# A change to a kernel

A Trainium2 kernel in raw Bass. Each change is traced through the code before it is run; then its result is given, and at the end why.

## The inputs

From the reference program:

~~~python
kernel_name = 'mk_adj_resnorm_d2_adj_r2_41788c'
_drawn_inputs = setup_inputs
def setup_inputs(seed: int=0):
    np.random.seed(seed)
    _w = jnp.asarray
    def _rec_inputs():
        import jax
        import jax.numpy as jnp
        _gk = jax.random.key(seed)
        x = -0.0002928 + 1 * jax.random.normal(jax.random.fold_in(_gk, 1), (2048, 256), jnp.float32)
        _a = jax.random.bernoulli(jax.random.fold_in(_gk, 2), 0.00195312, (2048, 2048))
        _a = jnp.logical_or(_a, jnp.swapaxes(_a, -1, -2))
        _a = jnp.logical_or(_a, jnp.eye(2048, dtype=bool))
        _af = _a.astype(jnp.float32)
        _af = _af * jax.random.uniform(jax.random.fold_in(_gk, 3), (2048, 2048), jnp.float32, 0.05, 5.41998)
        adj = _af
        return (x, adj)
    x, adj = _rec_inputs()
    def _L0_gnn_setup():
        import jax, jax.numpy as jnp
        import numpy as np
        N = 4096
        D = 256
        EPS = 1e-12
        key = jax.random.key(seed)
        k1, k2 = jax.random.split(key)
        cur = jax.random.normal(k1, (N, D), dtype=jnp.float32)
        incidence_m = jax.random.normal(k2, (N, N), dtype=jnp.float32)
        return {'cur': cur, 'incidence_m': incidence_m}
    _L0_gnn_all = _L0_gnn_setup()
    _L0_gnn_in = {k: v for k, v in _L0_gnn_all.items() if k in ()}
    del _L0_gnn_all
    def _L1_gnn_setup():
        import jax, jax.numpy as jnp
        import numpy as np
        N = 4096
        D = 256
        key = jax.random.key(seed)
        ks = jax.random.split(key, 6)
        s = 1.0 / np.sqrt(D)
        return {'x': jax.random.normal(ks[0], (N, D), jnp.float32), 'spatial_encoding': jax.random.normal(ks[1], (N, N), jnp.float32), 'edge_encoding': jax.random.normal(ks[2], (N, N), jnp.float32), 'Wq': jax.random.normal(ks[3], (D, D), jnp.float32) * s, 'bq': jnp.zeros((D,), jnp.float32), 'Wk': jax.random.normal(ks[4], (D, D), jnp.float32) * s, 'bk': jnp.zeros((D,), jnp.float32), 'Wv': jax.random.normal(ks[5], (D, D), jnp.float32) * s, 'bv': jnp.zeros((D,), jnp.float32)}
    _L1_gnn_all = _L1_gnn_setup()
    _L1_gnn_in = {k: v for k, v in _L1_gnn_all.items() if k in ('Wq', 'bq', 'Wk', 'bk', 'Wv', 'bv')}
    del _L1_gnn_all
    return {'x': x, 'adj': adj, 'L1_gnn_Wq': _L1_gnn_in['Wq'], 'L1_gnn_bq': _L1_gnn_in['bq'], 'L1_gnn_Wk': _L1_gnn_in['Wk'], 'L1_gnn_bk': _L1_gnn_in['bk'], 'L1_gnn_Wv': _L1_gnn_in['Wv'], 'L1_gnn_bv': _L1_gnn_in['bv']}
def setup_inputs(seed=0):
    import zlib
    import numpy as np
    out = dict(_drawn_inputs(seed))
    spreads = {'L1_gnn_bq': (0.0, 0.332), 'L1_gnn_bk': (0.0, 0.8), 'L1_gnn_bv': (0.0, 0.1)}
    factors = {}
    for name, (base, spread) in spreads.items():
        noise = np.random.default_rng([zlib.crc32(name.encode()), seed]).standard_normal(out[name].shape)
        drawn = base * np.exp(spread * noise) if base else spread * noise
        out[name] = jnp.asarray(drawn.astype(out[name].dtype))
    for name, factor in factors.items():
        out[name] = (out[name] * factor).astype(out[name].dtype)
    return out
~~~

## The kernel

This version passes the check below. Parts that the changes do not touch are left out, as marked.

~~~python
from contextlib import ExitStack
import numpy as np
import concourse.bass as bass
from concourse import mybir
F32 = mybir.dt.float32
F16 = mybir.dt.float16
BF16 = mybir.dt.bfloat16
ALU = mybir.AluOpType
ACT = mybir.ActivationFunctionType
AX = mybir.AxisListType
P = 128
LANES = 4
BANK = LANES * P
# ... lines 14 to 19 left out
def gnn_layers(nc, x, adj, wq, wk, wv_t, bq, bk, bv, out):
    N, D = x.shape
    NT = N // P
    KD = D // P
    NG = N // BANK
    HALF = N // 2
    RING = 4
# ... lines 27 to 29 left out
    with ExitStack() as ctx:
        def sb(name, shape, dt=F32):
            return ctx.enter_context(nc.sbuf_tensor(name, shape, dt))
        def ps(name, shape, dt=F32):
            return ctx.enter_context(nc.psum_tensor(name, shape, dt))
        def sem(name):
            return ctx.enter_context(nc.semaphore(name))
        ident = sb("ident", [P, P])
        ones = sb("ones", [P, P])
        minus_half = sb("minus_half", [P, 1])
        xs = sb("xs", [P, NT, D])
        x_split = sb("x_split", [P, NT, 2 * D], F16)
        wq_s = sb("wq_s", [P, KD, D])
        wk_s = sb("wk_s", [P, KD, D])
        wv_s = sb("wv_s", [P, KD, D])
        bq_s = sb("bq_s", [P, KD])
        bk_s = sb("bk_s", [P, KD])
        bv_s = sb("bv_s", [P, D])
        bq_wide = sb("bq_wide", [P, KD, P])
        g_hi = sb("g_hi", [P, KD, D], F16)
        g_lo = sb("g_lo", [P, KD, D], F16)
        y_bias = sb("y_bias", [P, KD])
        wv_u = sb("wv_u", [P, KD, D + 2])
        wv_hi = sb("wv_hi", [P, KD, D + 2], F16)
        wv_lo = sb("wv_lo", [P, KD, D + 2], F16)
        c_bias = sb("c_bias", [P, 1])
        adj_s = sb("adj_s", [P, RING, N])
        score = adj_s[:, RING - 2, :]
# ... lines 58 to 68 stand in the diff
        deg_parts = sb("deg_parts", [P, 2])
        deg_r = sb("deg_r", [P, NT])
        z = sb("z", [P, D])
# ... lines 72 to 75 left out
        x1_t = [sb(f"x1_t{i}", [P, D]) for i in range(2)]
        xt_hi = sb("xt_hi", [P, KD, N], F16)
        xt_lo = sb("xt_lo", [P, KD, N], F16)
        v_split = sb("v_split", [P, NT, 2 * D], F16)
        c_row = sb("c_row", [P, NT])
        y_t = sb("y_t", [P, KD, N])
        yt_hi = [sb(f"yt_hi{i}", [P, KD, P], F16) for i in range(2)]
        yt_lo = [sb(f"yt_lo{i}", [P, KD, P], F16) for i in range(2)]
        chunk_max = sb("chunk_max", [P, NG])
# ... lines 85 to 87 left out
        den = sb("den", [P, 1])
        den_r = sb("den_r", [P, NT])
# ... lines 90 to 100 stand in the diff
        w_loaded = sem("w_loaded")
        const_ready = sem("const_ready")
        ident_ready = sem("ident_ready")
        x_hi_done = sem("x_hi_done")
        x_split_done = sem("x_split_done")
# ... lines 106 to 108 left out
        g_split_done = sem("g_split_done")
# ... lines 110 to 112 left out
        sign_done = sem("sign_done")
        mask0_done = sem("mask0_done")
        count_done = sem("count_done")
        head_floor = sem("head_floor")
# ... lines 117 to 130 stand in the diff
        z_done = sem("z_done")
        stats_done = sem("stats_done")
# ... lines 133 to 139 left out
        xt_lo_done = sem("xt_lo_done")
# ... lines 141 to 144 left out
        y_kept = sem("y_kept")
        y_hi_done = sem("y_hi_done")
        y_lo_done = sem("y_lo_done")
        qk_done = sem("qk_done")
# ... lines 149 to 152 left out
        exp_done = sem("exp_done")
        den_r_done = sem("den_r_done")
        out_ready = sem("out_ready")
        out_stored = [sem(f"out_stored{i}") for i in range(2)]
        adj_rows = adj.rearrange("(t p) n -> t p n", p=P)
        out_rows = out.rearrange("(t p) d -> t p d", p=P)
        x_rows = x.rearrange("(t p) d -> p t d", p=P)
        XT = NT // NG
        def dma_count(n, b):
            return (n + 2 - b) * 8
        def wait_apart(eng, settled, *awaited):
            for reg, _, value in awaited:
                eng.reg_mov(reg, value)
            eng.wait_ge(settled, 1)
            for reg, semaphore, _ in awaited:
                eng.wait_ge(semaphore, reg)
# ... lines 169 to 233 stand in the diff
            pool_value = pool.alloc_register("pool_value")
            nc.gpsimd.memset(minus_half[:, :], -0.5).then_inc(const_ready, 1)
            nc.gpsimd.memset(ones[:, :], 1.0).then_inc(const_ready, 1)
            nc.gpsimd.memset(ident[:, :], 0.0).then_inc(const_ready, 1)
            pool.wait_ge(const_ready, 3)
            nc.gpsimd.affine_select(out=ident[:, :], in_=ident[:, :], compare_op=ALU.not_equal, fill=1.0,
                                    base=0, pattern=[[-1, P]], channel_multiplier=1).then_inc(ident_ready, 1)
            def head_norm(n, b):
                wait_apart(pool, const_ready, (pool_value, count_done, n + 1))
                nc.gpsimd.tensor_scalar(head_r[:, b:b + 1], count[:, b:b + 1], HEAD_EPS ** 2, None,
                                        ALU.max).then_inc(head_floor, 1)
                pool.wait_ge(head_floor, n + 1)
                nc.gpsimd.tensor_tensor(head_r[:, b:b + 1], head_r[:, b:b + 1], minus_half[:, :],
                                        ALU.pow).then_inc(head_done, 1)
# ... lines 248 to 250 left out
                                        ALU.pow).then_inc(rstd_done, 1)
            def keep_x1(t, b):
# ... lines 253 to 267 stand in the diff
            with pool.Fori(0, NT) as t:
                row_rstd(t + NT)
        @block.tensor
        def _(pe):
            def weights():
                pe.wait_ge(w_loaded, 16 * 6)
                pe.wait_ge(bq_wide_done, KD)
                for m in range(KD):
                    for k in range(KD):
                        nc.tensor.matmul(ps_w[:, m * D:(m + 1) * D], wq_s[:, k, m * P:(m + 1) * P],
                                         wk_s[:, k, :], start=(k == 0), stop=(k == KD - 1))
                for m in range(KD):
                    for k in range(KD):
                        nc.tensor.matmul(ps_b[:, m:m + 1], wk_s[:, k, m * P:(m + 1) * P], bq_s[:, k:k + 1],
                                         start=(k == 0), stop=(k == KD - 1))
                for m in range(KD):
                    for k in range(KD):
                        nc.tensor.matmul(ps_b[:, KD + m:KD + m + 1], wq_s[:, k, m * P:(m + 1) * P],
                                         bk_s[:, k:k + 1], start=(k == 0), stop=(k == KD - 1))
                for k in range(KD):
# ... lines 288 to 314 stand in the diff
                last.then_inc(xt_done, 1)
            def v_y_product(t, first=False):
                pe.wait_ge(xt_lo_done, t + 1)
                if not first:
                    pe.wait_ge(v_lo_done, t)
                xh = [xt_hi[:, k, bass.ts(t, P)] for k in range(KD)]
                xl = [xt_lo[:, k, bass.ts(t, P)] for k in range(KD)]
                for k in range(KD):
                    for a, (left, right) in enumerate(((xh, wv_hi), (xh, wv_lo), (xl, wv_hi))):
# ... lines 324 to 331 stand in the diff
                        for a, (left, right) in enumerate(((g_hi, xh), (g_hi, xl), (g_lo, xh))):
# ... lines 333 to 362 stand in the diff
                if not first:
                    pe.wait_ge(score_done, t * NG + (c + 1 - NG))
                cs = slice(c * BANK, (c + 1) * BANK)
                for k in range(KD):
                    for a, (left, right) in enumerate(((yt_hi[b], xt_hi), (yt_hi[b], xt_lo), (yt_lo[b], xt_hi))):
# ... lines 368 to 393 stand in the diff
                ts = slice(g * XT, (g + 1) * XT)
                act.dma_start(xs[:, ts, :], x_rows[:, ts, :]).then_inc(x_loaded[g], 16)
# ... lines 396 to 398 left out
            for name, src in ((wq_s, wq), (wk_s, wk), (wv_s, wv_t)):
                act.dma_start(name[:, :, :], src.rearrange("(k p) d -> p k d", p=P)).then_inc(w_loaded, 16)
            def sign_tile(n, b):
                act.wait_ge(adj_loaded[b], dma_count(n, b))
                if not isinstance(n, int) or n >= 2:
                    act.wait_ge(count_done, n)
                nc.scalar.activation(sign[:, :], adj_s[:, bass.ds(n % RING, 1), :], ACT.Sign).then_inc(sign_done, 1)
            def mask_tile(n, b):
                act.wait_ge(inc_done, n)
# ... lines 408 to 417 stand in the diff
                                     ps_xt[:, 0:KD * P].rearrange("p (k n) -> p k n", k=KD),
                                     ACT.Copy, scale=X_SCALE).then_inc(xt_hi_done, 1)
            def v_y_tile(t):
                act.wait_ge(v_done, t + 1)
                nc.scalar.activation(c_row[:, bass.ds(t, 1)], ps_v[:, D:D + 1], ACT.Identity,
                                     scale=2 * DEG_SCALE / (X_SCALE * W_SCALE), bias=c_bias[:, :])
                nc.scalar.activation(v_split[:, bass.ds(t, 1), 0:D], ps_v[:, 0:D], ACT.Copy,
                                     scale=1.0 / (X_SCALE * W_SCALE)).then_inc(v_hi_done, 1)
                act.wait_ge(y_done, t + 1)
                for m in range(KD):
# ... lines 428 to 463 stand in the diff
                                     scale=W_SCALE).then_inc(g_hi_done, 1)
# ... lines 465 to 526 stand in the diff
                nc.vector.scalar_tensor_tensor(out=z[:, :], in0=ps_o[b][:, 0:D], scalar=scale,
                                               in1=base, op0=ALU.mult, op1=ALU.add).then_inc(z_done, 1)
                dve.wait_ge(z_done, n + 1)
# ... lines 530 to 534 left out
            def normalise(n, dst, done):
                dve.wait_ge(rstd_done, n + 1)
                nc.vector.tensor_scalar(dst, z[:, :], mv[:, 0:1], rstd[:, :], ALU.subtract,
                                        ALU.mult).then_inc(done, 1)
            def edge(t, b):
                dve.wait_ge(deg_r_done, t + 1)
                if not isinstance(t, int) or t > 0:
                    dve.wait_ge(x1_done, t)
                residual(t, xs[:, bass.ds(t, 1), :], b, deg_r[:, bass.ds(t, 1)])
            def x1_tile(t, b, reuse=True):
                if reuse:
                    dve.wait_ge(xt_done, t - 1)
                    dve.wait_ge(x1_kept, t - 1)
                normalise(t, x1_t[b][:, :], x1_done)
            def xt_lo_tile(t):
                dve.wait_ge(xt_hi_done, t + 1)
                nc.vector.scalar_tensor_tensor(out=xt_lo[:, :, bass.ts(t, P)],
                                               in0=ps_xt[:, 0:KD * P].rearrange("p (k n) -> p k n", k=KD),
                                               scalar=X_SCALE, in1=xt_hi[:, :, bass.ts(t, P)],
                                               op0=ALU.mult, op1=ALU.subtract).then_inc(xt_lo_done, 1)
            def v_lo_tile(t):
                dve.wait_ge(v_hi_done, t + 1)
                nc.vector.scalar_tensor_tensor(out=v_split[:, bass.ds(t, 1), D:2 * D], in0=ps_v[:, 0:D],
# ... lines 558 to 574 stand in the diff
            dve.wait_ge(adj_loaded[0], 16)
            nc.vector.tensor_scalar(mask[:, HALF:N], adj_s[:, 0, HALF:N], 0.0, 0.0, ALU.is_gt, ALU.add,
                                    accum_out=deg_parts[:, 1:2]).then_inc(mask0_done, 1)
# ... lines 578 to 587 stand in the diff
            dve.wait_ge(head_done, 1)
# ... lines 589 to 613 stand in the diff
                nc.vector.tensor_scalar(bq_wide[:, k, :], ones[:, :], bq_s[:, k:k + 1], None,
# ... lines 615 to 622 stand in the diff
                                    ALU.mult).then_inc(w_bias_done, 1)
            for k in range(KD):
                nc.vector.tensor_scalar(wv_u[:, k, D:D + 2], ps_b[:, KD + k:KD + k + 1].to_broadcast([P, 2]),
                                        W_SCALE, None, ALU.mult).then_inc(wv_u_done, 1)
            dve.wait_ge(g_hi_done, KD)
            for m in range(KD):
                nc.vector.scalar_tensor_tensor(out=g_lo[:, m, :], in0=ps_w[:, m * D:(m + 1) * D], scalar=W_SCALE,
                                               in1=g_hi[:, m, :], op0=ALU.mult,
# ... lines 631 to 644 stand in the diff
                    if not isinstance(t, int) or t > 0:
                        dve.wait_ge(exp_done, t)
                wait_apart(dve, x_split_done, (dve_value, qk_done, t * NG + c + 1))
                cs = slice(c * BANK, (c + 1) * BANK)
                nc.vector.tensor_tensor_reduce(score[:, cs], ps_s[c][:, :], adj_s[:, b, cs], 1.0, -3.0e38,
                                               ALU.add, ALU.max, chunk_max[:, c:c + 1]).then_inc(score_done, 1)
            def softmax_bias(t):
                dve.wait_ge(score_done, t * NG + NG)
                nc.vector.tensor_reduce(row_max[:, :], chunk_max[:, :], AX.X, ALU.max).then_inc(row_max_done, 1)
                dve.wait_ge(row_max_done, t + 1)
                nc.vector.scalar_tensor_tensor(out=top[:, :], in0=row_max[:, :], scalar=2.0,
                                               in1=c_row[:, bass.ds(t, 1)], op0=ALU.mult,
                                               op1=ALU.add).then_inc(top_done, 1)
# ... lines 658 to 667 stand in the diff
                    dve.wait_ge(out_ready, t)
                else:
                    dve.wait_ge(x1_done, NT)
                residual(t + NT, xs[:, bass.ds(t, 1), :], b, den_r[:, bass.ds(t, 1)])
            def out_tile(t, b, reuse=True):
                if reuse:
                    dve.wait_ge(out_stored[b], dma_count(t - 2, b))
                normalise(t + NT, out_t[b][:, :], out_ready)
            def y_lo_tile(t, b):
# ... lines 677 to 697 stand in the diff
            score_chunk(0, 0, 0)
# ... lines 699 to 720 stand in the diff
    def blocks(b):
# ... lines 722 to 739 left out
~~~

## The check

Each version is built for the chip and then run in the instruction-level simulator with its race detector on. The run must end, and the outputs must be finite and agree with the reference within bounds. A version can fail by a data race, a semaphore race, a deadlock, NaN or inf, wrong values, a read of memory that it has not written, or a refusal by the build. The simulator fills memory that was never written with NaN and refuses most reads of bytes that still belong to an earlier tile.

## Change 1, to the kernel above

~~~diff
--- before.py
+++ after.py
@@ -58,11 +58,9 @@
         prob = adj_s[:, RING - 1, :]
         sign = sb("sign", [P, N], BF16)
         mask = sb("mask", [P, N], BF16)
-        inc = sb("inc", [P, N])
+        inc = [sb(f"inc{i}", [P, N]) for i in range(2)]
         count = sb("count", [P, 2])
         head_r = sb("head_r", [P, 2])
-        row_hi = [sb(f"row_hi{i}", [P, N], F16) for i in range(2)]
-        row_lo = [sb(f"row_lo{i}", [P, N], F16) for i in range(2)]
         t_hi = [sb(f"t_hi{i}", [P, NT, P], F16) for i in range(2)]
         t_lo = [sb(f"t_lo{i}", [P, NT, P], F16) for i in range(2)]
         deg = sb("deg", [P, 1])
@@ -90,11 +88,10 @@
         out_t = [sb(f"out_t{i}", [P, D]) for i in range(2)]
         ps_o = [ps(f"ps_o{i}", [P, BANK]) for i in range(2)]
         ps_s = [ps(f"ps_s{i}", [P, BANK]) for i in range(NG)]
-        ps_xt = ps("ps_xt", [P, BANK])
-        ps_v = ps("ps_v", [P, BANK])
-        ps_y = ps_s[NG - 1]
-        ps_w = ps_s[0]
-        ps_b = ps_s[1]
+        ps_t = [ps(f"ps_t{i}", [P, BANK]) for i in range(2)]
+        ps_xt, ps_v = ps_t
+        ps_y = ps_xt
+        ps_w, ps_b = ps_t
         adj_loaded = [sem(f"adj_loaded{i}") for i in range(2)]
         adj_half_loaded = sem("adj_half_loaded")
         x_loaded = [sem(f"x_loaded{i}") for i in range(NG)]
@@ -117,14 +114,9 @@
         head_done = sem("head_done")
         inc0_done = sem("inc0_done")
         inc_done = sem("inc_done")
-        hi0_done = sem("hi0_done")
+        trans_done = sem("trans_done")
         hi_done = sem("hi_done")
-        lo0_done = sem("lo0_done")
         lo_done = sem("lo_done")
-        hi0_turned = sem("hi0_turned")
-        lo0_turned = sem("lo0_turned")
-        hi_turned = [sem(f"hi_turned{i}") for i in range(2)]
-        lo_turned = [sem(f"lo_turned{i}") for i in range(2)]
         prod_done = sem("prod_done")
         deg_done = sem("deg_done")
         deg_r_done = sem("deg_r_done")
@@ -169,65 +161,40 @@
         block = ctx.enter_context(nc.Block())
         @block.sync
         def _(sp):
-            sp_value = sp.alloc_register("sp_value")
-            sp_value2 = sp.alloc_register("sp_value2")
-            def load_adj1(n, b):
+            def load_adj1(n, slot):
                 if not isinstance(n, int) or n >= RING:
-                    sp.wait_ge(inc_done, n - (RING - 1))
-                if not isinstance(n, int) or n >= 2:
-                    sp.wait_ge(adj_loaded[b], dma_count(n - 2, b))
-                sp.dma_start(adj_s[:, bass.ds(n % RING, 1), :], adj_rows[n, :, :]).then_inc(adj_loaded[b], 16)
+                    sp.wait_ge(count_done, n - 1)
+                sp.dma_start(adj_s[:, slot, :], adj_rows[n, :, :]).then_inc(adj_loaded[slot % 2], 16)
             def load_adj2(t, b, first=False):
                 if first:
-                    sp.wait_ge(inc_done, NT - RING + t + 1)
+                    sp.wait_ge(count_done, NT + t - 1)
                 else:
                     sp.wait_ge(score_done, (t - 1) * NG)
                 sp.dma_start(adj_s[:, b, :], adj_rows[t, :, :]).then_inc(adj_loaded[b], 16)
-            def turn(n, b, first=False):
-                free = [] if first else [(sp_value2, prod_done, n - 1)]
-                wait_apart(sp, adj_loaded[0], (sp_value, hi_done, n + 1), *free)
-                sp.dma_start_transpose(t_hi[b][:, :, :], row_hi[b][:, :]).then_inc(hi_turned[b], 16)
-                wait_apart(sp, adj_loaded[0], (sp_value, lo_done, n + 1))
-                sp.dma_start_transpose(t_lo[b][:, :, :], row_lo[b][:, :]).then_inc(lo_turned[b], 16)
             def store_out(t, b):
                 sp.wait_ge(out_ready, t + 1)
                 sp.dma_start(out_rows[t, :, :], out_t[b][:, :]).then_inc(out_stored[b], 16)
             sp.dma_start(adj_s[:, 0, 0:HALF], adj_rows[0, :, 0:HALF]).then_inc(adj_half_loaded, 16)
             sp.dma_start(adj_s[:, 0, HALF:N], adj_rows[0, :, HALF:N]).then_inc(adj_loaded[0], 16)
             load_adj1(1, 1)
-            load_adj1(2, 0)
-            load_adj1(3, 1)
-            for h in range(2):
-                hs = slice(h * HALF, (h + 1) * HALF)
-                ts = slice(h * NT // 2, (h + 1) * NT // 2)
-                sp.wait_ge(hi0_done, h + 1)
-                sp.dma_start_transpose(t_hi[0][:, ts, :], row_hi[0][:, hs]).then_inc(
-                    hi_turned[0] if h else hi0_turned, 16)
-                sp.wait_ge(lo0_done, h + 1)
-                sp.dma_start_transpose(t_lo[0][:, ts, :], row_lo[0][:, hs]).then_inc(
-                    lo_turned[0] if h else lo0_turned, 16)
-            turn(1, 1, first=True)
-            with sp.Fori(2, NT - 3, 2) as n:
-                for b in range(2):
-                    load_adj1(n + b + 2, b)
-                    turn(n + b, b)
+            sp.wait_ge(adj_loaded[0], 16)
+            load_adj1(2, 2)
+            sp.wait_ge(adj_loaded[1], 16)
+            load_adj1(3, 3)
+            with sp.Fori(RING, NT - RING + 1, RING) as n:
+                for slot in range(RING):
+                    load_adj1(n + slot, slot)
             for b in range(2):
                 load_adj2(b, b, first=True)
-                turn(NT - 2 + b, b)
-            turn(NT, 0)
             load_adj2(2, 0)
-            turn(NT + 1, 1)
             load_adj2(3, 1)
             with sp.Fori(2, NT - 3, 2) as t:
                 for b in range(2):
-                    turn(t + b + NT, b)
                     load_adj2(t + b + 2, b)
                     store_out(t + b - 2, b)
+            for t in range(NT - 4, NT):
+                store_out(t, t % 2)
             for b in range(2):
-                turn(2 * NT - 2 + b, b)
-                store_out(NT - 4 + b, b)
-            for b in range(2):
-                store_out(NT - 2 + b, b)
                 sp.wait_ge(out_stored[b], 16 * (NT // 2))
         @block.gpsimd
         def _(pool):
@@ -253,15 +220,16 @@
                 pool.wait_ge(x1_done, t + 1)
                 nc.gpsimd.tensor_tensor(xs[:, bass.ds(t, 1), :], x1_t[b][:, :], bv_s[:, :],
                                         ALU.add).then_inc(x1_kept, 1)
-            for n in range(4):
+            for n in range(3):
                 head_norm(n, n % 2)
             pool.wait_ge(w_loaded, 16 * 6)
             pool.wait_ge(x_split_done, NG)
             with pool.Fori(0, NT - 5, 2) as t:
                 for b in range(2):
+                    head_norm(t + b + 3, 1 - b)
                     row_rstd(t + b)
-                    head_norm(t + b + 4, b)
                     keep_x1(t + b, b)
+            head_norm(NT - 1, 1)
             for t in range(NT - 4, NT):
                 row_rstd(t)
                 keep_x1(t, t % 2)
@@ -288,27 +256,24 @@
                     last = nc.tensor.matmul(ps_b[:, 2 * KD:2 * KD + 1], bq_wide[:, k, :], bk_s[:, k:k + 1],
                                             start=(k == 0), stop=(k == KD - 1))
                 last.then_inc(g_done, 1)
-            def hi_part(b, right, js):
-                for j in js:
-                    for c in range(2):
-                        nc.tensor.matmul(ps_o[b][:, 0:D], t_hi[b][:, j, :], right[:, j, c * D:(c + 1) * D],
-                                         start=(j == 0 and c == 0), stop=False)
-            def lo_part(b, right, js):
-                for j in js:
-                    last = nc.tensor.matmul(ps_o[b][:, 0:D], t_lo[b][:, j, :], right[:, j, 0:D],
-                                            start=False, stop=(j == NT - 1))
-                return last
-            def product(n, b, right, free=True):
-                if free:
-                    pe.wait_ge(z_done, n - 1)
-                pe.wait_ge(hi_turned[b], dma_count(n, b))
-                hi_part(b, right, range(NT))
-                pe.wait_ge(lo_turned[b], dma_count(n, b))
-                lo_part(b, right, range(NT)).then_inc(prod_done, 1)
+            def transpose_group(src, g, bank):
+                for i in range(LANES):
+                    c = (g * LANES + i) * P
+                    last = nc.tensor.transpose(bank[:, i * P:(i + 1) * P], src[:, c:c + P], ident[:, :])
+                last.then_inc(trans_done, 1)
+            def product_group(b, g, right):
+                for j in range(g * LANES, (g + 1) * LANES):
+                    for a, (left, c) in enumerate(((t_hi[b], 0), (t_hi[b], D), (t_lo[b], 0))):
+                        last = nc.tensor.matmul(ps_o[b][:, 0:D], left[:, j, :], right[:, j, c:c + D],
+                                                start=(j == 0 and a == 0), stop=(j == NT - 1 and a == 2))
+                if g == NG - 1:
+                    last.then_inc(prod_done, 1)
             def x1_transpose(t, b, first=False):
                 pe.wait_ge(x1_done, t + 1)
-                if not first:
-                    pe.wait_ge(xt_lo_done, t)
+                if first:
+                    pe.wait_ge(g_split_done, KD)
+                else:
+                    pe.wait_ge(y_kept, t * KD)
                 for k in range(KD):
                     last = nc.tensor.transpose(ps_xt[:, k * P:(k + 1) * P], x1_t[b][:, k * P:(k + 1) * P],
                                                ident[:, :])
@@ -324,8 +289,6 @@
                         last = nc.tensor.matmul(ps_v[:, 0:D + 2], left[k], right[:, k, :],
                                                 start=(k == 0 and a == 0), stop=(k == KD - 1 and a == 2))
                 last.then_inc(v_done, 1)
-                if not first:
-                    pe.wait_ge(y_kept, t * KD)
                 for m in range(KD):
                     gs = slice(m * P, (m + 1) * P)
                     for k in range(KD):
@@ -333,30 +296,43 @@
                             last = nc.tensor.matmul(ps_y[:, gs], left[:, k, gs], right[k],
                                                     start=(k == 0 and a == 0), stop=(k == KD - 1 and a == 2))
                 last.then_inc(y_done, 1)
-            def layer1_step(s, b, z=True, vy=True, free=True):
-                product(s, b, x_split, free)
-                if z:
-                    x1_transpose(s - 1, 1 - b, first=not vy)
-                if vy:
-                    v_y_product(s - 2, first=(vy == "first"))
+            def layer1_step(t, b, trans=True, prod=True, vy=True, xt=True, first=False):
+                for g in range(NG):
+                    if trans:
+                        if g == 0:
+                            pe.wait_ge(inc_done, t + 1)
+                        if not first:
+                            pe.wait_ge(lo_done, t * NG + (g + 1 - NG))
+                        transpose_group(inc[b], g, ps_s[g])
+                    if prod:
+                        if g == 0 and xt:
+                            pe.wait_ge(z_done, t - 1)
+                        pe.wait_ge(lo_done, t * NG + (g + 1 - NG))
+                        product_group(1 - b, g, x_split)
+                    if g == 0 and vy:
+                        v_y_product(t - 3, first=(vy == "first"))
+                if xt:
+                    x1_transpose(t - 2, b, first=(vy is False))
+            pe.wait_ge(ident_ready, 1)
+            for g in range(NG):
+                if g % 2 == 0:
+                    pe.wait_ge(inc0_done, g // 2 + 1)
+                transpose_group(inc[0], g, ps_s[g])
+            for g in range(NG):
+                pe.wait_ge(x_split_done, g + 1)
+                pe.wait_ge(lo_done, g + 1)
+                product_group(0, g, x_split)
+            pe.wait_ge(inc_done, 2)
+            for g in range(NG):
+                transpose_group(inc[1], g, ps_s[g])
             weights()
-            for h in range(2):
-                js = range(h * NT // 2, (h + 1) * NT // 2)
-                pe.wait_ge(x_split_done, (h + 1) * NG // 2)
-                pe.wait_ge(hi_turned[0] if h else hi0_turned, 16)
-                hi_part(0, x_split, js)
-                pe.wait_ge(lo_turned[0] if h else lo0_turned, 16)
-                last = lo_part(0, x_split, js)
-            last.then_inc(prod_done, 1)
-            pe.wait_ge(ident_ready, 1)
-            layer1_step(1, 1, vy=False, free=False)
+            layer1_step(2, 0, vy=False)
             pe.wait_ge(wv_hi_done, 2)
-            pe.wait_ge(g_split_done, KD)
-            layer1_step(2, 0, vy="first")
-            layer1_step(3, 1)
-            with pe.Fori(4, NT - 1, 2) as s:
+            layer1_step(3, 1, vy="first")
+            with pe.Fori(4, NT - 1, 2) as t:
                 for b in range(2):
-                    layer1_step(s + b, b)
+                    layer1_step(t + b, b)
+            layer1_step(NT, 0, trans=False)
             def qk_chunk(t, b, c, first):
                 if c == 0:
                     pe.wait_ge(y_lo_done, t + 1)
@@ -368,26 +344,33 @@
                         last = nc.tensor.matmul(ps_s[c][:, :], left[:, k, :], right[:, k, cs],
                                                 start=(k == 0 and a == 0), stop=(k == KD - 1 and a == 2))
                 last.then_inc(qk_done, 1)
-            def layer2_step(t, b, qk=True, pv=True):
-                if qk:
-                    for c in range(NG):
-                        qk_chunk(t, b, c, first=not pv and t == 0)
-                if pv:
-                    product(t + (NT - 2), b, v_split)
+            def layer2_step(t, b, qk=True, first=False):
+                for c in range(NG):
+                    if qk:
+                        qk_chunk(t, b, c, first=False)
+                    if c == 0:
+                        pe.wait_ge(exp_done, t)
+                    if not (first and c < 2):
+                        pe.wait_ge(lo_done, (t + (NT - 1)) * NG + (c - 1))
+                    transpose_group(prob, c, ps_t[c % 2])
+                pe.wait_ge(z_done, t + (NT - 2))
+                for g in range(NG):
+                    pe.wait_ge(lo_done, (t + (NT - 1)) * NG + g + 1)
+                    product_group(1 - b, g, v_split)
             v_y_product(NT - 2)
+            pe.wait_ge(lo_done, NT * NG)
             for c in range(NG - 1):
                 qk_chunk(0, 0, c, first=True)
             x1_transpose(NT - 1, 1)
             v_y_product(NT - 1)
+            qk_chunk(0, 0, NG - 1, first=True)
             pe.wait_ge(y_kept, NT * KD)
-            qk_chunk(0, 0, NG - 1, first=True)
-            layer2_step(1, 1, pv=False)
             pe.wait_ge(v_lo_done, NT)
+            layer2_step(1, 1, first=True)
             with pe.Fori(2, NT - 1, 2) as t:
                 for b in range(2):
                     layer2_step(t + b, b)
-            for t in range(NT, NT + 2):
-                layer2_step(t, t % 2, qk=False)
+            layer2_step(NT, 0, qk=False)
         @block.scalar
         def _(act):
             for g in range(NG):
@@ -408,10 +391,9 @@
                 act.wait_ge(sign_done, n)
                 nc.scalar.activation(mask[:, :], sign[:, :], ACT.Relu,
                                      accum_out=count[:, b:b + 1]).then_inc(count_done, 1)
-            def hi_tile(n, b, src, reuse=True):
-                if reuse:
-                    act.wait_ge(hi_turned[b], dma_count(n - 2, b))
-                nc.scalar.copy(row_hi[b][:, :], src).then_inc(hi_done, 1)
+            def hi_group(n, b, g, bank):
+                act.wait_ge(trans_done, n + 1)
+                nc.scalar.copy(t_hi[b][:, g * LANES:(g + 1) * LANES, :], bank[:, :]).then_inc(hi_done, 1)
             def xt_hi_tile(t):
                 act.wait_ge(xt_done, t + 1)
                 nc.scalar.activation(xt_hi[:, :, bass.ts(t, P)],
@@ -428,36 +410,36 @@
                     nc.scalar.activation(y_t[:, m, bass.ts(t, P)], ps_y[:, m * P:(m + 1) * P], ACT.Identity,
                                          scale=Y_SCALE / (X_SCALE * W_SCALE),
                                          bias=y_bias[:, m:m + 1]).then_inc(y_kept, 1)
-            def layer1_step(s, b, inc_ahead=True, mask_ahead=True, xt=True, vy=True):
+            def x_hi_part(g):
+                ts = slice(g * XT, (g + 1) * XT)
+                act.wait_ge(x_loaded[g], 16)
+                nc.scalar.copy(x_split[:, ts, 0:D], xs[:, ts, :]).then_inc(x_hi_done, 1)
+            def layer1_step(t, b, trans=True, ahead=True, xt=True, reuse=True):
                 if xt:
-                    xt_hi_tile(s - 2)
-                if vy:
-                    v_y_tile(s - 3)
-                if mask_ahead:
-                    sign_tile(s + 3, 1 - b)
-                if inc_ahead:
-                    act.wait_ge(inc_done, s + 3)
-                    hi_tile(s + 2, b, inc[:, :])
-                if mask_ahead:
-                    mask_tile(s + 3, 1 - b)
-            for h in range(2):
-                hs = slice(h * HALF, (h + 1) * HALF)
-                act.wait_ge(inc0_done, h + 1)
-                nc.scalar.copy(row_hi[0][:, hs], inc[:, hs]).then_inc(hi0_done, 1)
-            act.wait_ge(hi0_done, 2)
-            act.sem_inc(hi_done, 1)
+                    xt_hi_tile(t - 3)
+                if trans and reuse:
+                    act.wait_ge(prod_done, t - 1)
+                for g in range(NG):
+                    if trans:
+                        hi_group(t * NG + g, b, g, ps_s[g])
+                    if g == 0 and xt:
+                        v_y_tile(t - 3)
+                    if g == 1 and ahead:
+                        sign_tile(t + 2, b)
+                    if g == 2 and ahead:
+                        mask_tile(t + 2, b)
+            x_hi_part(0)
+            x_hi_part(1)
             sign_tile(1, 1)
-            act.wait_ge(inc_done, 1)
-            act.wait_ge(sign_done, 1)
-            nc.scalar.activation(mask[:, :], sign[:, :], ACT.Relu, accum_out=count[:, 1:2]).then_inc(count_done, 1)
+            for g in range(NG):
+                hi_group(g, 0, g, ps_s[g])
+                if g == 1:
+                    mask_tile(1, 1)
+                    x_hi_part(2)
+            x_hi_part(3)
             sign_tile(2, 0)
-            act.wait_ge(inc_done, 2)
-            hi_tile(1, 1, inc[:, :], reuse=False)
             mask_tile(2, 0)
-            sign_tile(3, 1)
-            act.wait_ge(inc_done, 3)
-            hi_tile(2, 0, inc[:, :])
-            mask_tile(3, 1)
+            layer1_step(1, 1, xt=False, reuse=False)
             act.wait_ge(g_done, 1)
             for m in range(KD):
                 nc.scalar.activation(g_hi[:, m, :], ps_w[:, m * D:(m + 1) * D], ACT.Copy,
@@ -465,62 +447,61 @@
             act.wait_ge(wv_u_done, 2 * KD)
             nc.scalar.copy(wv_hi[:, :, :], wv_u[:, :, :]).then_inc(wv_hi_done, 1)
             act.wait_ge(w_bias_done, 2)
-            layer1_step(1, 1, xt=False, vy=False)
-            layer1_step(2, 0, vy=False)
+            layer1_step(2, 0, xt=False)
             layer1_step(3, 1)
-            with act.Fori(4, NT - 5, 2) as s:
+            with act.Fori(4, NT - 3, 2) as t:
                 for b in range(2):
-                    layer1_step(s + b, b)
-            layer1_step(NT - 4, 0)
-            layer1_step(NT - 3, 1, mask_ahead=False)
-            layer1_step(NT - 2, 0, inc_ahead=False, mask_ahead=False)
-            layer1_step(NT - 1, 1, inc_ahead=False, mask_ahead=False)
-            layer1_step(NT, 0, inc_ahead=False, mask_ahead=False)
+                    layer1_step(t + b, b)
+            layer1_step(NT - 2, 0, ahead=False)
+            layer1_step(NT - 1, 1, ahead=False)
+            layer1_step(NT, 0, trans=False, ahead=False)
             def y_hi_tile(t, b):
                 nc.scalar.copy(yt_hi[b][:, :, :], y_t[:, :, bass.ts(t, P)]).then_inc(y_hi_done, 1)
-            def layer2_step(t, b, first=False, y=True):
+            def layer2_step(t, b, pv=True, y=True):
+                if y:
+                    act.wait_ge(qk_done, t * NG)
+                    y_hi_tile(t + 1, 1 - b)
+                if pv:
+                    for g in range(NG):
+                        hi_group((t + (NT - 1)) * NG + g, 1 - b, g, ps_t[g % 2])
+                    act.wait_ge(den_r_done, t)
                 act.wait_ge(bias_done, t + 1)
-                if not first:
-                    act.wait_ge(den_r_done, t)
-                    act.wait_ge(lo_done, t + NT)
                 nc.scalar.activation(prob, score, ACT.Exp, scale=2.0, bias=exp_bias[:, :],
                                      accum_out=den[:, :]).then_inc(exp_done, 1)
-                act.wait_ge(exp_done, t + 1)
-                hi_tile(t + NT, b, prob)
-                if y:
-                    if not first:
-                        act.wait_ge(qk_done, t * NG)
-                    y_hi_tile(t + 1, 1 - b)
             act.wait_ge(y_kept, 2 * KD)
             y_hi_tile(0, 0)
             y_hi_tile(1, 1)
+            xt_hi_tile(NT - 2)
             v_y_tile(NT - 2)
             xt_hi_tile(NT - 1)
             v_y_tile(NT - 1)
             act.wait_ge(y_kept, NT * KD)
-            layer2_step(0, 0, first=True, y=False)
+            layer2_step(0, 0, pv=False, y=False)
             with act.Fori(1, NT - 2, 2) as t:
                 for b in range(2):
                     layer2_step(t + b, 1 - b)
             layer2_step(NT - 1, 1, y=False)
+            for g in range(NG):
+                hi_group((2 * NT - 1) * NG + g, 1, g, ps_t[g % 2])
         @block.vector
         def _(dve):
             dve_value = dve.alloc_register("dve_value")
             def inc_tile(n, b):
                 dve.wait_ge(head_done, n + 1)
-                dve.wait_ge(lo_done, n)
+                if not isinstance(n, int) or n >= 2:
+                    dve.wait_ge(trans_done, (n - 1) * NG)
                 dve.wait_ge(deg_r_done, n)
                 nc.vector.scalar_tensor_tensor(
-                    out=inc[:, :], in0=mask[:, :], scalar=head_r[:, b:b + 1],
+                    out=inc[b][:, :], in0=mask[:, :], scalar=head_r[:, b:b + 1],
                     in1=adj_s[:, bass.ds(n % RING, 1), :],
                     op0=ALU.mult, op1=ALU.add, accum_out=deg[:, :]).then_inc(inc_done, 1)
                 dve.wait_ge(inc_done, n + 1)
                 nc.vector.reciprocal(deg_r[:, bass.ds(n, 1)], deg[:, :]).then_inc(deg_r_done, 1)
-            def lo_tile(n, b, src, reuse=True):
+            def lo_group(n, b, g, bank):
                 dve.wait_ge(hi_done, n + 1)
-                if reuse:
-                    dve.wait_ge(lo_turned[b], dma_count(n - 2, b))
-                nc.vector.tensor_tensor(row_lo[b][:, :], src, row_hi[b][:, :],
+                nc.vector.tensor_tensor(t_lo[b][:, g * LANES:(g + 1) * LANES, :],
+                                        bank[:, :].rearrange("p (a n) -> p a n", a=LANES),
+                                        t_hi[b][:, g * LANES:(g + 1) * LANES, :],
                                         ALU.subtract).then_inc(lo_done, 1)
             def residual(n, base, b, scale):
                 dve.wait_ge(prod_done, n + 1)
@@ -558,17 +539,24 @@
                                                scalar=1.0 / (X_SCALE * W_SCALE),
                                                in1=v_split[:, bass.ds(t, 1), 0:D],
                                                op0=ALU.mult, op1=ALU.subtract).then_inc(v_lo_done, 1)
-            def layer1_step(s, b, ahead=True, xt=True, vy=True, reuse=True):
-                edge(s - 1, 1 - b)
+            def layer1_step(t, b, trans=True, ahead=True, z=True, xt=True, reuse=True):
+                if xt:
+                    xt_lo_tile(t - 3)
+                if z:
+                    edge(t - 2, b)
+                if trans:
+                    lo_group(t * NG, b, 0, ps_s[0])
                 if ahead:
-                    inc_tile(s + 2, b)
+                    inc_tile(t + 1, 1 - b)
+                if z:
+                    x1_tile(t - 2, b, reuse)
+                if trans:
+                    lo_group(t * NG + 1, b, 1, ps_s[1])
                 if xt:
-                    xt_lo_tile(s - 2)
-                if vy:
-                    v_lo_tile(s - 3)
-                x1_tile(s - 1, 1 - b, reuse)
-                if ahead:
-                    lo_tile(s + 2, b, inc[:, :])
+                    v_lo_tile(t - 3)
+                if trans:
+                    lo_group(t * NG + 2, b, 2, ps_s[2])
+                    lo_group(t * NG + 3, b, 3, ps_s[3])
             dve.wait_ge(adj_half_loaded, 16)
             nc.vector.tensor_scalar(mask[:, 0:HALF], adj_s[:, 0, 0:HALF], 0.0, 0.0, ALU.is_gt, ALU.add,
                                     accum_out=deg_parts[:, 0:1]).then_inc(mask0_done, 1)
@@ -578,10 +566,8 @@
             dve.wait_ge(mask0_done, 2)
             nc.vector.tensor_tensor(count[:, 0:1], deg_parts[:, 0:1], deg_parts[:, 1:2],
                                     ALU.add).then_inc(count_done, 1)
-            def x_split_part(g):
+            def x_lo_part(g):
                 ts = slice(g * XT, (g + 1) * XT)
-                dve.wait_ge(x_loaded[g], 16)
-                nc.vector.tensor_copy(x_split[:, ts, 0:D], xs[:, ts, :]).then_inc(x_hi_done, 1)
                 dve.wait_ge(x_hi_done, g + 1)
                 nc.vector.tensor_tensor(x_split[:, ts, D:2 * D], xs[:, ts, :], x_split[:, ts, 0:D],
                                         ALU.subtract).then_inc(x_split_done, 1)
@@ -589,25 +575,21 @@
             for h in range(2):
                 hs = slice(h * HALF, (h + 1) * HALF)
                 nc.vector.scalar_tensor_tensor(
-                    out=inc[:, hs], in0=mask[:, hs], scalar=head_r[:, 0:1], in1=adj_s[:, 0, hs],
+                    out=inc[0][:, hs], in0=mask[:, hs], scalar=head_r[:, 0:1], in1=adj_s[:, 0, hs],
                     op0=ALU.mult, op1=ALU.add, accum_out=deg_parts[:, h:h + 1]).then_inc(inc0_done, 1)
             dve.wait_ge(inc0_done, 2)
             nc.vector.tensor_tensor(deg[:, :], deg_parts[:, 0:1], deg_parts[:, 1:2],
                                     ALU.add).then_inc(deg_done, 1)
-            for h in range(2):
-                hs = slice(h * HALF, (h + 1) * HALF)
-                dve.wait_ge(hi0_done, h + 1)
-                nc.vector.tensor_tensor(row_lo[0][:, hs], inc[:, hs], row_hi[0][:, hs],
-                                        ALU.subtract).then_inc(lo0_done, 1)
+            dve.sem_inc(inc_done, 1)
             dve.wait_ge(deg_done, 1)
             nc.vector.reciprocal(deg_r[:, 0:1], deg[:, :]).then_inc(deg_r_done, 1)
-            dve.wait_ge(lo0_done, 2)
-            dve.sem_inc(lo_done, 1)
-            dve.sem_inc(inc_done, 1)
-            for g in range(NG):
-                x_split_part(g)
+            for g in range(2):
+                x_lo_part(g)
+                lo_group(g, 0, g, ps_s[g])
+            for g in range(2, NG):
+                lo_group(g, 0, g, ps_s[g])
+                x_lo_part(g)
             inc_tile(1, 1)
-            lo_tile(1, 1, inc[:, :], reuse=False)
             dve.wait_ge(w_loaded, 16 * 6)
             dve.wait_ge(const_ready, 2)
             for k in range(KD):
@@ -615,8 +597,7 @@
                                         ALU.mult).then_inc(bq_wide_done, 1)
                 nc.vector.tensor_scalar(wv_u[:, k, 0:D], wv_s[:, k, :], W_SCALE, None,
                                         ALU.mult).then_inc(wv_u_done, 1)
-            inc_tile(2, 0)
-            lo_tile(2, 0, inc[:, :])
+            layer1_step(1, 1, z=False, xt=False)
             dve.wait_ge(g_done, 1)
             nc.vector.tensor_scalar(y_bias[:, :], ps_b[:, 0:KD], Y_SCALE, None, ALU.mult).then_inc(w_bias_done, 1)
             nc.vector.tensor_scalar(c_bias[:, :], ps_b[:, 2 * KD:2 * KD + 1], 2 * DEG_SCALE, None,
@@ -631,14 +612,14 @@
                                                op1=ALU.subtract).then_inc(g_split_done, 1)
             dve.wait_ge(wv_hi_done, 1)
             nc.vector.tensor_tensor(wv_lo[:, :, :], wv_u[:, :, :], wv_hi[:, :, :], ALU.subtract).then_inc(wv_hi_done, 1)
-            layer1_step(1, 1, xt=False, vy=False, reuse=False)
-            layer1_step(2, 0, vy=False, reuse=False)
-            layer1_step(3, 1)
-            with dve.Fori(4, NT - 3, 2) as s:
+            layer1_step(2, 0, xt=False, reuse=False)
+            layer1_step(3, 1, reuse=False)
+            with dve.Fori(4, NT - 3, 2) as t:
                 for b in range(2):
-                    layer1_step(s + b, b)
-            layer1_step(NT - 2, 0, ahead=False)
+                    layer1_step(t + b, b)
+            layer1_step(NT - 2, 0)
             layer1_step(NT - 1, 1, ahead=False)
+            layer1_step(NT, 0, trans=False, ahead=False)
             def score_chunk(t, b, c):
                 if c == 0:
                     dve.wait_ge(adj_loaded[b], dma_count(t + NT, b))
@@ -658,10 +639,9 @@
                 dve.wait_ge(top_done, t + 1)
                 nc.vector.scalar_tensor_tensor(out=exp_bias[:, :], in0=c_row[:, bass.ds(t, 1)], scalar=P_SHIFT,
                                                in1=top[:, :], op0=ALU.add, op1=ALU.subtract).then_inc(bias_done, 1)
-            def prob_lo_tile(t, b):
+            def row_sum(t):
                 dve.wait_ge(exp_done, t + 1)
                 nc.vector.reciprocal(den_r[:, bass.ds(t, 1)], den[:, :]).then_inc(den_r_done, 1)
-                lo_tile(t + NT, b, prob)
             def attend(t, b):
                 dve.wait_ge(den_r_done, t + 1)
                 if not isinstance(t, int) or t > 0:
@@ -677,21 +657,23 @@
                 dve.wait_ge(y_hi_done, t + 1)
                 nc.vector.tensor_tensor(yt_lo[b][:, :, :], y_t[:, :, bass.ts(t, P)], yt_hi[b][:, :, :],
                                         ALU.subtract).then_inc(y_lo_done, 1)
-            def layer2_step(t, b, z=True, y=True, reuse=True):
+            def layer2_step(t, b, z=True, pv=True, y=True, reuse=True):
                 if z:
-                    attend(t - 3, 1 - b)
+                    attend(t - 2, b)
+                if y:
+                    y_lo_tile(t + 1, 1 - b)
                 for c in range(NG):
                     score_chunk(t, b, c)
+                    if c == 0 and pv:
+                        row_sum(t - 1)
+                    if pv:
+                        lo_group((t + (NT - 1)) * NG + c, 1 - b, c, ps_t[c % 2])
                     if z and c == 1:
-                        out_tile(t - 3, 1 - b, reuse)
+                        out_tile(t - 2, b, reuse)
                 softmax_bias(t)
-                if y:
-                    y_lo_tile(t + 1, 1 - b)
-                prob_lo_tile(t, b)
             y_lo_tile(0, 0)
             y_lo_tile(1, 1)
             xt_lo_tile(NT - 2)
-            v_lo_tile(NT - 3)
             edge(NT - 1, 1)
             v_lo_tile(NT - 2)
             x1_tile(NT - 1, 1)
@@ -699,22 +681,26 @@
             score_chunk(0, 0, 1)
             xt_lo_tile(NT - 1)
             score_chunk(0, 0, 2)
+            v_lo_tile(NT - 1)
             score_chunk(0, 0, 3)
             softmax_bias(0)
-            v_lo_tile(NT - 1)
-            prob_lo_tile(0, 0)
             dve.wait_ge(x1_kept, NT)
             layer2_step(1, 1, z=False)
-            layer2_step(2, 0, z=False)
+            layer2_step(2, 0, reuse=False)
             layer2_step(3, 1, reuse=False)
-            layer2_step(4, 0, reuse=False)
-            with dve.Fori(5, NT - 2, 2) as t:
+            with dve.Fori(4, NT - 3, 2) as t:
                 for b in range(2):
-                    layer2_step(t + b, 1 - b)
+                    layer2_step(t + b, b)
+            layer2_step(NT - 2, 0)
             layer2_step(NT - 1, 1, y=False)
-            for t in range(NT, NT + 3):
-                attend(t - 3, (t - 3) % 2)
-                out_tile(t - 3, (t - 3) % 2)
+            attend(NT - 2, 0)
+            row_sum(NT - 1)
+            for g in range(NG):
+                lo_group((2 * NT - 1) * NG + g, 1, g, ps_t[g % 2])
+                if g == 0:
+                    out_tile(NT - 2, 0)
+            attend(NT - 1, 1)
+            out_tile(NT - 1, 1)
 def kernel(x, adj, L1_gnn_Wq, L1_gnn_bq, L1_gnn_Wk, L1_gnn_bk, L1_gnn_Wv, L1_gnn_bv):
     import concourse.bacc as bacc
     from concourse.bass_utils import run_bass_kernel_spmd
~~~

### Trace

1. Hunks in order.
   - Buffers: `inc` becomes two rows; `row_hi`/`row_lo` go.
   - PSUM: `ps_t[0..1]` carry xt/v, y (=`ps_xt`) and w/b; `ps_s` loses its aliases.
   - Semaphores: `trans_done` replaces the `turned` family.
   - SP: DMA transposes go; ring loads wait on `count_done`.
   - Pool: `head_norm` runs three ahead.
   - PE: `transpose_group`, `product_group`, new `layer1_step`/`layer2_step`.
   - ACT: `hi_group`, `x_hi_part`, new steps.
   - DVE: `lo_group`, `x_lo_part`, `row_sum`, new steps and tail.
   - Constants: NT=16, NG=4, KD=2, RING=4, LANES=4, XT=4.

2. Space. SBUF loses 4×4 KiB and gains 8 KiB, so it shrinks. PSUM holds 2 `ps_o` + 4 `ps_s` + 2 `ps_t` = 8 banks, exactly full.

3. Is a ring slot overwritten early? Load 4 into slot 0 waits `count_done, n - 1` = 3, so mask 2 is done. Mask 2 waited `inc_done` 2, so inc tiles 0 and 1 are done, and slot 0's reader is finished. In general load n implies inc n-3 is done. The loop gives n=4,8,12 with slots 0..3, so tiles 4..15. `load_adj2(0)` waits 15: mask 14, hence inc 13; slot 0 held tile 12. `load_adj2(1)` waits 16: inc 14; slot 1 held tile 13.

4. Can two DMAs be in flight on one `adj_loaded`? The DMA page warns that early completions then fill the count. Load 2 follows `wait_ge(adj_loaded[0], 16)`, load 3 follows the same for [1]. Load 4 needs mask 2, whose sign waited 32. In layer 2, load 2 needs `score_done` 4, and score tile 0 waited `dma_count(16,0)` = 144 = nine loads. No overlap.

5. Tile 0. DVE waits `inc0_done` 2, then `sem_inc(inc_done)`. PE transposes groups 0,1 after `inc0_done` 1 and 2,3 after 2. ACT order is x_hi 0,1, sign 1, hi 0,1, mask 1 (needs `inc_done` 1), x_hi 2, hi 2,3, x_hi 3. DVE order is x_lo0, lo0, x_lo1, lo1, lo2, x_lo2, lo3, x_lo3. Each is fed by an earlier ACT item, so there is no cycle. Product group g reads x tiles 4g..4g+3 after `x_split_done` g+1.

6. Layout: does PE give what the DMA gave? Bank column block i holds `src[:, c:c+P]` transposed, c=(4g+i)·128, landing at `t_hi[:, 4g+i, :]`. `left[:, j, :]` is therefore block j transposed, as stationary operand needed. ACT copies a [P,512] bank into [P,4,128]. Element counts and order agree and the destination is contiguous. Whether the builder demands equal ranks is not shown; `sign[:, :]` against a [P,1,N] input is a mixed rank, but only with a unit dimension. A residual risk of refusal remains. DVE uses an explicit rearrange; one PSUM input and one SBUF input are legal.

7. Does weights() collide? `ps_t` is unused until then. `x1_transpose(0, first)` waits `g_split_done` 2, after all `ps_w` readers. `ps_v` overwrites `ps_b` after `wv_hi_done` 2, which DVE raises after its `ps_b` reads.

8. PE step 2: `inc_done` 3; transposes into `ps_s[g]` wait `lo_done` 5+g, tile 1's group g. Product tile 1 waits `z_done` 1. DVE step 2 begins with edge(0), needing `prod_done` 1, already raised. DVE's g_done work needs PE's weights, which precede this wait. No deadlock.

9. Step t in general, say 6.
   - PE trans tile 6 needs inc 6, made in DVE step 5.
   - Product 5 needs z tile 4, DVE step 6, first items xt_lo(3), edge(4).
   - `v_y_product(3)` needs xt_lo 3, whose transpose ended PE step 5.
   - inc 7 overwrites `inc[1]` after `trans_done` 24, the end of tile 5's transposes.
   - inc 7 needs head 7. Pool does it before row_rstd(4) and after keep_x1(3), from DVE step 5. Its count 7 comes from ACT step 5.

   All arrows point backward.

10. The shared bank y/xt. `v_y_product(t)` writes `ps_y` after `xt_lo_done` t+1, so both readers of the transposed x1 are finished. The next `x1_transpose(t)` waits `y_kept` 2t, both halves of y t-1 evacuated. Step 3 passes vy="first", so `vy is False` is false and it waits `y_kept` 2, tile 0. Correct.

11. `t_hi[b]` reuse in layer 1: ACT waits `prod_done` t-1, i.e. products through t-2. At t=2 that is 1. Holds.

12. Counts and the final steps of layer 1. ACT signs reach 15 at step 13; DVE incs reach 15 at step 14. Step 16 does product 15, v_y(13), x1_transpose(14). Pool heads: 0..2, then 3..14, then 15.

13. Bridge. PE: v_y(14), `lo_done` 64, qk chunks 0..2, x1_transpose(15) (`y_kept` 30), v_y(15), qk chunk 3. DVE: xt_lo(14), edge(15), v_lo(14), x1(15), score 0,1, xt_lo(15), score 2, v_lo(15), score 3. ACT: xt_hi(14), v_y(14), xt_hi(15), v_y(15). PE's v_y(15) needs `v_lo_done` 15 and `xt_lo_done` 16, both ahead of score 3. No circle.

14. Layer 2 banks. Step 1, c=0 and 1 write `ps_t` after `y_kept` 32 and `v_lo_done` 16. c=2 waits `lo_done` 65, c=3 66; step 2 c=0 waits 67, the previous group 2. Each is the last reader of that bank. Step 16: 123 at c=0, matching groups 120..122.

15. Is `t_hi` overwritten under a product in layer 2, where `hi_group` waits no `prod_done`? Tile t+15's `trans_done` comes from transposes issued after product t+14 on PE. The TensorE page states matmuls start and complete in program order, so product t+13, the old reader, is finished. `t_lo` follows through `hi_done`.

16. Is prob overwritten under its transpose? ACT at step t does four `hi_group`s of prob t-1 before Exp t, waiting every `trans_done`. Score waits `exp_done` t. den waits `den_r_done` t, raised by row_sum(t-1) at c=0. Product waits `z_done` t+14: at t=3, 17, which is attend(0) in DVE step 2.

17. y path and stores. ACT y_hi(t+1) waits qk 4t; yt of parity 1-b was read by qk t-1. SP issues load t+2, then store t-2. out_tile(2) in step 4 needs store 0, issued after `score_done` 12. At step 15, out_tile(13) needs 96 = six stores through 11. Tail out_tile(14) and (15) need 112. `hi_group`/`lo_group` 124..127 pair up.

18. Weighing. No ordering fault or count error was found. The riskiest new access is the unguarded `t_hi` overwrite in layer 2, closed by `act.wait_ge(trans_done, n + 1)` with PE order. Remaining doubt lies with the mixed-rank copy in `hi_group` and lines left out. The forecast is a pass.

Verdict before the run: it passes the check (chance of passing: 82 in 100).

### Result

The version passed the check.

## Why change 1 passed

A near version failed with a data race:

~~~text
PsumBankConflict: PSUM bank conflict (core 0): PE WRITE(ps_t0) and the earlier Activation READ(ps_t0) both use PSUM bank 6, partitions 0-31, and nothing orders them: the earlier instruction is Activation instruction #43 and engine PE is only synchronized with Activation instructions through #39.
Prior Instruction I-1519 : ACT Activation out=[dt.float32@y_t_set+2048:[[4096, 128], [1, 128]]] in=[dt.float32@ps_t0_set+128:[[512, 128], [1, 128]], dt.float32@y_bias_set+1:[[2, 128], [1, 1]], 0.125, 0] func=ActivationFunctionType.Identity  update:S[y_kept]++1
[cut]
~~~

From that version to this one (the hunks that bear on the fault; 3 others are left out):

~~~diff
--- before.py
+++ after.py
@@ -271,7 +271,8 @@
             def x1_transpose(t, b, first=False):
                 pe.wait_ge(x1_done, t + 1)
-                if not first:
-                    pe.wait_ge(y_kept, (t - 1) * KD)
-                    pe.wait_ge(xt_lo_done, t)
+                if first:
+                    pe.wait_ge(g_split_done, KD)
+                else:
+                    pe.wait_ge(y_kept, t * KD)
                 for k in range(KD):
                     last = nc.tensor.transpose(ps_xt[:, k * P:(k + 1) * P], x1_t[b][:, k * P:(k + 1) * P],
~~~

The easiest place to break is the bank that `ps_xt, ps_v = ps_t` and `ps_y = ps_xt` now share. At step s, PE runs `v_y_product(s-3)` and then `x1_transpose(s-2)` into the same bank. ScalarE may still be reading y tile s-3 there.

The guard is `pe.wait_ge(y_kept, t * KD)`. Each y tile raises `y_kept` twice, so transposing tile t needs both halves of y tiles 0 to t-1 to be out. Transpose 1 waits for 2, transpose 15 for 30. In the other direction, `xt_lo_done` at t+1 frees the bank before y is written.

The near version waited for `(t - 1) * KD`, one tile short: 0 instead of 2 at transpose 1. `xt_lo_done` at t says nothing about y tile t-1. The message fits: the prior access is the second-half y evacuation (`ps_t0` at +128), the next a PE write to `ps_t0`, and PE is synchronized only through Activation #39 while the read is #43. The message does not name the PE instruction, but the output offset 2048 is the second half of y tile 0, and the first PE write to `ps_t0` after that tile in the code is `x1_transpose` of tile 1.

In the kernel before the change, `ps_y` was `ps_s[NG - 1]`, a different bank from `ps_xt`. The rule comes from the PSUM page and the message: two engines on one bank and quadrant need an order.

On a chip. No chip run of this version is shown, and a pass in the simulator leaves that open.

The trace in hindsight. The forecast was right. Step 10 decided it: it names the shared bank, both directions and the value 2t, which is what the near version lacked. The counts recompute: 144 is nine loads; the `ps_t` waits are 65, 66, 67 and 123; the stores need 96 and 112. Step 18 ranked the `t_hi` overwrite as riskiest, and step 15's argument for it holds, but the near run points to the bank of step 10. The pass settles the doubt of steps 6 and 18 about the copy of a flat bank into [P,4,128] for this builder. Step 18 also left the omitted lines open; the pass leaves no fault there that this check sees.

To carry over. When a change folds two PSUM tiles into one bank, take each PE write to it and compute whether its wait covers the last evacuation of the other tile, for the immediately preceding tile and not the one before.
